# A change to a kernel

A Trainium2 kernel in raw Bass. Each change is traced through the code before it is run; then its result is given, and at the end why.

## The inputs

From the reference program:

~~~python
kernel_name = 'mk_cond_seq_d4_seqx_r4_98c09a'
~~~

The reference program's inputs, by name, type and shape:

~~~text
x: float32 [2, 1024, 256]
cond_1024: float32 [2, 256]
L0_cond_attention_weights: float32 [256, 16]
L0_cond_temperature: float32 [1, 1, 16]
L0_cond_values: float32 [256, 16, 64]
L0_cond_operator: float32 [1024, 256]
L0_cond_ff1: float32 [512, 256]
L0_cond_ff1_bias: float32 [1, 1, 256]
L0_cond_ff2: float32 [256, 256]
L0_cond_ff2_bias: float32 [1, 1, 256]
L0_cond_ln_gamma: float32 [256]
L0_cond_ln_beta: float32 [256]
L1_cond_norm1_w: float32 [256]
L1_cond_film1_w: float32 [256, 512]
L1_cond_film1_b: float32 [512]
L1_cond_q_w: float32 [256, 256]
L1_cond_q_b: float32 [256]
L1_cond_k_w: float32 [256, 256]
L1_cond_k_b: float32 [256]
L1_cond_v_w: float32 [256, 256]
L1_cond_v_b: float32 [256]
L1_cond_proj_w: float32 [256, 256]
L1_cond_proj_b: float32 [256]
L1_cond_norm2_w: float32 [256]
L1_cond_film2_w: float32 [256, 512]
L1_cond_film2_b: float32 [512]
L1_cond_mlp_w1: float32 [256, 1024]
L1_cond_mlp_b1: float32 [1024]
L1_cond_mlp_w2: float32 [1024, 256]
L1_cond_mlp_b2: float32 [256]
L2_cond_ln_g: float32 [256]
L2_cond_ln_b: float32 [256]
L2_cond_Wg: float32 [256, 256]
L2_cond_bg: float32 [256]
L2_cond_Wb: float32 [256, 256]
L2_cond_bb: float32 [256]
L2_cond_Wqkv: float32 [768, 256]
L2_cond_bqkv: float32 [768]
L2_cond_Wp: float32 [256, 256]
L2_cond_bp: float32 [256]
L2_cond_W1: float32 [1024, 256]
L2_cond_b1: float32 [1024]
L2_cond_W2: float32 [256, 1024]
L2_cond_b2: float32 [256]
L3_cond_W_ada: float32 [256, 256]
L3_cond_b_ada: float32 [256]
L3_cond_ln1_g: float32 [256]
L3_cond_ln1_b: float32 [256]
L3_cond_Wqkv: float32 [3072, 256]
L3_cond_qn_g: float32 [64]
L3_cond_qn_b: float32 [64]
L3_cond_kn_g: float32 [64]
L3_cond_kn_b: float32 [64]
L3_cond_Wout: float32 [256, 1024]
L3_cond_mlp_g: float32 [256]
L3_cond_mlp_b: float32 [256]
L3_cond_Wgate: float32 [8, 256]
L3_cond_fc1s: float32 [8, 1024, 256]
L3_cond_b1s: float32 [8, 1024]
L3_cond_fc2s: float32 [8, 256, 1024]
L3_cond_b2s: float32 [8, 256]
~~~

## The kernel

This version passes the check below. Parts that the changes do not touch are left out, as marked.

~~~python
from contextlib import ExitStack
import concourse.bass as bass
from concourse import mybir
F32 = mybir.dt.float32
BF16 = mybir.dt.bfloat16
F32R = mybir.dt.float32r
U32 = mybir.dt.uint32
I32 = mybir.dt.int32
ALU = mybir.AluOpType
ACT = mybir.ActivationFunctionType
AX = mybir.AxisListType
P = 128
B, S, D = 2, 1024, 256
T = B * S // P
TB = S // P
KF = D // P
C = 512
NC = B * S // C
TC = C // P
H = 16
# ... lines 21 to 23 left out
CT = CAP // P
class Semaphores:
    def __init__(self, nc):
        self.nc, self.held = nc, []
    def sem(self, name):
        self.held.append(self.nc.alloc_semaphore(name=name))
        return self.held[-1]
# ... lines 31 to 37 left out
    def __init__(self, nc, sems, name):
        self.nc, self.sems, self.name, self.ctx = nc, sems, name, ExitStack()
# ... lines 40 to 44 left out
    def sb(self, name, shape, dt=F32):
        return self.ctx.enter_context(self.nc.sbuf_tensor(f"{self.name}_{name}", shape, dt))
    def ps(self, name, shape=(P, C), dt=F32):
        return self.ctx.enter_context(self.nc.psum_tensor(f"{self.name}_{name}", list(shape), dt))
    def sem(self, name):
        return self.sems.sem(f"{self.name}_{name}")
# ... lines 51 to 54 left out
    def __init__(self, s, g, w, banks):
        self.g, self.w, self.banks, M = g, w, banks, self.M
        self.fw = [s.sb(f"film_w{i}", [P, KF, 2 * D]) for i in range(2)]
        self.fb = [s.sb(f"film_b{i}", [P, M]) for i in range(2)]
        self.nw = [s.sb(f"film_n{i}", [P, KF]) for i in range(2)]
        self.raw = s.sb("film_raw", [P, 2, M, B])
        self.loaded, self.summed, self.read, self.made = (s.sem(f"film_{n}") for n in ("loaded", "summed", "read", "made"))
    def sp_load(self, sp):
        w = self.w
        for kf in range(KF):
# ... lines 65 to 88 left out
                dve.tensor_scalar(g["gain"][:, i, k, :], raw[:, i, k, :], 1.0, nw[i][:, k:k + 1],
                                  ALU.add, ALU.mult).then_inc(self.made, 1)
                dve.tensor_copy(g["shift"][:, i, k, :], raw[:, i, KF + k, :]).then_inc(self.made, 1)
# ... lines 92 to 94 left out
    HD = 64
    def __init__(self, s, g, w2, w3, film, banks):
        self.g, self.w2, self.w3, self.film, self.banks = g, w2, w3, film, banks
# ... lines 98 to 107 left out
        self.steps = 0
    def sp_load(self, sp):
        g, w2, w3 = self.g, self.w2, self.w3
        for t_, src in ((self.wgT, w2["WgT"]), (self.wbT, w2["WbT"]), (self.waT, w3["WadaT"])):
            sp.dma_start(t_[:, :, :], src.rearrange("(k p) n -> p k n", p=P)).then_inc(self.loaded, 16)
        for t_, src in ((self.lg, w2["lng"]), (self.lb, w2["lnb"]), (self.bg, w2["bg"]), (self.bb, w2["bb"]),
                        (self.ba, w3["bada"]), (self.l1b, w3["l1b"]), (self.l1g, w3["l1g"])):
            sp.dma_start(t_[:, :], columns(src), allow_slow_non_contiguous=True).then_inc(self.loaded, 16)
        for t_, src in ((self.rlg, w2["lng"]), (self.rlb, w2["lnb"]), (self.rbg, w2["bg"]), (self.rbb, w2["bb"])):
# ... lines 117 to 121 left out
        for t_, src in ((g["mlpg"], w3["mlpg"]), (g["mlpb"], w3["mlpb"])):
# ... lines 123 to 152 left out
    def step(self, dve, ins):
        self.steps += 1
        ins.then_inc(self.step_, 1)
        dve.wait_ge(self.step_, self.steps)
# ... lines 157 to 167 left out
            self.step(dve, dve.tensor_scalar(g["shift3"][:, k, :], colb[:, (2 * KF + k) * B:(2 * KF + k + 1) * B],
                                             self.ba[:, k:k + 1], self.l1b[:, k:k + 1], ALU.add, ALU.add))
        dve.tensor_copy(g["gain3"][:, :, :], self.l1g[:, :].unsqueeze(2).broadcast_to([P, KF, B])).then_inc(self.read, 1)
# ... lines 171 to 190 left out
class CentredWeights:
    HD = 64
    NQ = 3 * H * 64
    def __init__(self, s, g, w):
        self.g, self.w = g, w
        self.raw = s.sb("centre_raw", [P, self.NQ])
        self.tree, self.mean = s.sb("centre_tree", [P, 2 * H, self.HD // 2]), s.sb("centre_mean", [P, 2 * H])
        self.sums = 0
        self.loaded, self.kept, self.totals, self.means, self.centred, self.rounded, self.rest = (
            s.sem(f"centre_{n}") for n in ("loaded", "kept", "totals", "means", "centred", "rounded", "rest"))
# ... lines 201 to 214 left out
        qk = self.raw[:, 0:2 * H * self.HD].rearrange("p (n d) -> p n d", d=self.HD)
        src, n = qk, self.HD // 2
# ... lines 217 to 233 left out
def layer0(nc, sems, g, x, w, w1, w2, w3, nt):
    EPS_ATT, EPS_LN = 1e-30, 1e-6
    FT = H * 64 // P
    with Stage(nc, sems, "l0") as s:
        X, xT = g["X"], g["xT"]
        aw = s.sb("aw", [P, KF, H])
        val = [s.sb(f"val_{n}", [P, KF, H * 64], F32R) for n in ("hi", "lo")]
        op = [s.sb(f"op_{n}", [P, FT, D], F32R) for n in ("hi", "lo")]
        ff1 = s.sb("ff1", [P, 2 * KF, D])
        ff1o = [s.sb(f"ff1o_{n}", [P, KF, D], F32R) for n in ("hi", "lo")]
        ff2 = s.sb("ff2", [P, KF, D])
        temp = s.sb("temp", [H, 1])
# ... lines 246 to 249 left out
        cp = [s.sb(f"csum_{n}", [P, KF, C], F32R) for n in ("hi", "lo")]
# ... lines 251 to 258 left out
        ap = [s.sb(f"aT_{n}", [P, 3, C], F32R) for n in ("hi", "lo")]
        oT = s.sb("oT", [P, KF, C])
        oTp = [s.sb(f"oT_{n}", [P, KF, C], F32R) for n in ("hi", "lo")]
# ... lines 262 to 264 left out
        st, mv, rstd = s.sb("st", [P, T, 6]), s.sb("mv", [P, T, 2]), s.sb("rstd", [P, T])
# ... lines 266 to 270 left out
        later = LaterGains(s, g, w2, w3, film, bank[6:8])
# ... lines 272 to 279 left out
        ahead, madei, xturned, xcopied, xcopied_a = (s.sem(n) for n in ("l1_weights", "ident_made", "x_turned", "x_copied", "x_copied_odd"))
        xloaded = [s.sem(f"x_loaded{c}") for c in range(NC)]
        scores = [bank[n] for n in (0, 1, 6, 7)]
        ident = g["ident"]
# ... lines 284 to 451 left out
            def score(c):
                pe.wait_ge(xcopied, c + 1)
                pe.wait_ge(xcopied_a, c + 1)
                for kf in range(KF):
                    mm = pe.matmul(scores[c][0:H, :], aw[:, kf, :], xT[:, kf, c * C:(c + 1) * C],
                                   start=kf == 0, stop=kf == KF - 1)
                mm.then_inc(atts, 1)
# ... lines 459 to 547 left out
        def _(dve):
            n_ch = [0]
            def step(ins):
                n_ch[0] += 1
                ins.then_inc(ch, 1)
                dve.wait_ge(ch, n_ch[0])
# ... lines 554 to 581 left out
            PIECES = 4
# ... lines 583 to 625 left out
            for c in range(NC):
# ... lines 627 to 661 left out
                for t in range(TC):
# ... lines 663 to 665 left out
                    to = X if c == NC - 1 else res
                    dve.tensor_tensor(to[:, tt, :], bank[4 + t // 2][:, (t % 2) * D:(t % 2 + 1) * D], res[:, tt, :],
# ... lines 668 to 678 stand in the diff
    OWN = 0
    def __init__(self, s, X, gain, shift, ident, banks, eps, mean=True, bufs=2, name="norm"):
        self.X, self.gain, self.shift, self.ident, self.banks = X, gain, shift, ident, banks
        self.eps, self.mean, self.bufs = eps, mean, bufs
        self.st, self.mv = s.sb(f"{name}_st", [P, T, 6]), s.sb(f"{name}_mv", [P, T, 2])
        self.rstd, self.sq = s.sb(f"{name}_rstd", [P, T]), s.sb(f"{name}_sq", [P, T])
        self.xn = s.sb(f"{name}_xn", [P, 2 * TC, D])
        self.out = s.sb(f"{name}_out", [P, bufs, KF, C])
        self.chain, self.inverse, self.root = s.sem(f"{name}_chain"), s.sem(f"{name}_inverse"), s.sem(f"{name}_root")
        self.normed, self.turned, self.ready = s.sem(f"{name}_normed"), s.sem(f"{name}_turned"), s.sem(f"{name}_ready")
        self.steps = 0
    def slot(self, c, t):
        return self.xn[:, (c % 2) * TC + t, :]
    def step(self, dve, ins):
        self.steps += 1
        ins.then_inc(self.chain, 1)
        dve.wait_ge(self.chain, self.steps)
    def dve_stats(self, dve, c):
        ts = slice(c * TC, (c + 1) * TC)
# ... lines 698 to 715 left out
    def act_root(self, act, c):
        act.wait_ge(self.inverse, c + 1 - self.OWN)
        ts = slice(c * TC, (c + 1) * TC)
        act.activation(self.rstd[:, ts], self.rstd[:, ts], ACT.Sqrt).then_inc(self.root, 1)
# ... lines 720 to 736 left out
        for kf in range(KF):
# ... lines 738 to 743 left out
        for kf in range(KF):
# ... lines 745 to 751 left out
    def __init__(self, sems, carry, X, eps, mean, name):
        self.X, self.eps, self.mean, self.bufs, self.steps = X, eps, mean, 2, 0
        at = self.SMALL
        self.xnA = carry[:, self.FIRST].rearrange("p (t d) -> p t d", d=D)
        self.st = carry[:, at:at + 6 * T].rearrange("p (t n) -> p t n", n=6)
        self.mv = carry[:, at + 6 * T:at + 8 * T].rearrange("p (t n) -> p t n", n=2)
        self.rstd, self.sq = carry[:, at + 8 * T:at + 9 * T], carry[:, at + 9 * T:at + 10 * T]
        self.chain, self.inverse, self.root, self.normed, self.turned, self.ready = (sems.sem(f"{name}_{n}") for n in (
            "chain", "inverse", "root", "normed", "turned", "ready"))
    def attach(self, s, gain, shift, ident, banks):
        self.gain, self.shift, self.ident, self.banks = gain, shift, ident, banks
        self.xnB = s.sb("norm_xn", [P, TC, D])
        self.out = s.sb("norm_out", [P, self.bufs, KF, C])
        return self
    def slot(self, c, t):
        return (self.xnB if c % 2 else self.xnA)[:, t, :]
# ... lines 768 to 772 left out
def layer1_qkv(nc, sems, g, w, norm):
    with Stage(nc, sems, "l1qkv") as s:
        full, vf = s.sb("qk", [P, 2 * KF, C]), s.sb("v", [P, TC, D])
        X = g["X"]
        wq, wk, wv = (g[f"l1_{n}"] for n in ("qw", "kw", "vw"))
        st, mv, rstd = s.sb("l0_st", [P, TC, 6]), s.sb("l0_mv", [P, TC, 2]), s.sb("l0_rstd", [P, TC])
# ... lines 779 to 782 left out
        nt = norm.attach(s, g["gain"][:, 0], g["shift"][:, 0], g["ident"], bank[0:2])
        chain0, inverse0, root0, gained0, done0 = (s.sem(f"l0_{n}") for n in ("chain", "inverse", "root", "gained", "done"))
        loaded, scaled, qks, qkc, vs, vc, qkh, qkl, vh, vl = (s.sem(n) for n in (
            "loaded", "bias_scaled", "qk_sum", "qk_copied", "v_sum", "v_copied", "qk_hi", "qk_lo", "v_hi", "v_lo"))
# ... lines 787 to 901 left out
        X, qp, kp, vp, ident = g["X"], g["qp"], g["kp"], g["vp"], g["ident"]
        wp, bp = s.sb("wp", [P, KF, D]), g["l1_bp"]
        prob = s.sb("prob", [P, 2, S])
        pT = [s.sb(f"pT_{n}", [P, 2, TB, C], F32R) for n in ("hi", "lo")]
        oT = g["l1_oT"]
        nmax, total, inv = (s.sb(n, [P, T]) for n in ("nmax", "total", "inv"))
        score = [s.ps(f"score{i}", (P, S)) for i in range(2)]
        ring = [s.ps(f"ring{i}") for i in range(2)]
        ob = [s.ps(f"out{i}") for i in range(KF)]
        (loaded, xbs, scores, maxes, exps, filled, his, emptied, outs, outc, inverse) = (s.sem(n) for n in (
            "loaded", "bias_added", "scores", "maxes", "exps", "ring_filled", "turned_hi", "ring_emptied", "out_sum",
            "out_copied", "inverse"))
        ahead = s.sem("mlp_weights")
# ... lines 915 to 1049 left out
def layer1_mlp(nc, sems, g, w, w2nd, norm, nxt):
    F = 4 * D // P
    with Stage(nc, sems, "l1mlp") as s:
        X = g["X"]
# ... lines 1054 to 1057 left out
        yp = [s.sb(f"y_{n}", [P, 2, F, C], F32R) for n in ("hi", "lo")]
        w1p = [s.sb(f"w1_{n}", [P, KF, 4 * D], F32R) for n in ("hi", "lo")]
        w2p = [s.sb(f"w2_{n}", [P, F, D], F32R) for n in ("hi", "lo")]
        xp = [s.sb(f"x_{n}", [P, 2, KF, C], F32R) for n in ("hi", "lo")]
        bank = [s.ps(f"bank{i}") for i in range(8)]
        nt = norm.attach(s, g["gain"][:, 1], g["shift"][:, 1], g["ident"], bank[0:2])
# ... lines 1064 to 1216 left out
    LAG = 3
    N = B * H
# ... lines 1219 to 1254 left out
        def store(n):
            sp.wait_ge(self.ocopied, n + 1)
            for c in range(2):
                sp.dma_start(self.out[n, :, c * C:(c + 1) * C],
                             self.osb[c * self.hd:(c + 1) * self.hd, n % 2, :]).then_inc(self.stored[n % 2], 16)
# ... lines 1260 to 1277 left out
        def score(g):
            n, t = divmod(g, TB)
            u = n % 2
            if t == 0:
                self.need(pe, self.loaded[u], (n // 2 + u) * 16 * self.LOADS)
            self.need(pe, self.exps, g - 1)
            for i, (x, y) in enumerate(PASSES):
                for c in range(2):
                    r = slice(c * self.hd, (c + 1) * self.hd)
                    mm = pe.matmul(self.score[t % 2][:, c * C:(c + 1) * C], self.Q[u][r, x, t * P:(t + 1) * P],
                                   self.K[u][r, y, :], start=i == 0, stop=i == 2)
            mm.then_inc(self.scores, 1)
# ... lines 1290 to 1373 left out
def load_pair(sp, tiles, parts, m, hd, loaded):
    (K, Q), (q, k) = tiles, parts
    for h in range(2):
        n, r = 2 * m + h, 64 * h
        sp.dma_start(Q[r:r + 2 * hd, :].bitcast(F32), q[n, :, :, :].rearrange("p d s -> (p d) s")).then_inc(loaded, 16)
        sp.dma_start(K[r + hd:r + 3 * hd, :].bitcast(F32), k[n, :, :, :].rearrange("p d s -> (p d) s")).then_inc(loaded, 16)
        sp.dma_start(Q[r + 2 * hd:r + 3 * hd, :].bitcast(F32), q[n, 0, :, :]).then_inc(loaded, 16)
        sp.dma_start(K[r:r + hd, :].bitcast(F32), k[n, 0, :, :]).then_inc(loaded, 16)
class NarrowPairs:
    LAG = 2
    N = B * H // 2
    SLOTS = 4
    EARLY = 2
    LOADS = 8
# ... lines 1388 to 1394 stand in the diff
        self.Q = self.Q + [s.sb("Q3", [P, S], F32R)]
        self.vs = s.sb("vs", [P, self.SLOTS, 2, TB, self.mw])
# ... lines 1397 to 1405 left out
        self.stored = [s.sem(f"stored{i}") for i in range(2)]
        (self.constants, self.staged, self.rowsums, self.maxes, self.high, self.split, self.turned, self.shifted,
         self.scores, self.exps, self.mixed, self.ocopied) = (s.sem(n) for n in (
# ... lines 1409 to 1414 stand in the diff
    def there(self, m):
# ... lines 1416 to 1421 stand in the diff
        def load(m):
            u = m % self.SLOTS
            self.need(sp, self.scores, 4 * TB * (m - self.SLOTS + 1))
            load_pair(sp, (self.K[u], self.Q[u]), (self.q, self.k), m, hd, self.loaded[u])
        def store(m):
            o = m % 2
            sp.wait_ge(self.ocopied, m + 1)
            for h in range(2):
                for c in range(2):
                    r = self.mw * (2 * h + c)
                    sp.dma_start(self.out[2 * m + h, :, c * C:(c + 1) * C], self.osb[r:r + hd, o, :]).then_inc(self.stored[o], 16)
            sp.dma_start(self.sums[2 * m:2 * m + 2, :].rearrange("a (c w) -> (a c) w", w=C),
                         self.osb[hd:P:self.mw, o, :]).then_inc(self.stored[o], 16)
        def place_shift(m):
            u = m % self.SLOTS
            sp.wait_ge(self.turned, m + 1)
            for h in range(2):
                for q in range(4):
# ... lines 1440 to 1445 stand in the diff
        for m in self.TURNS:
            if m == 3:
                self.side.sp_load(sp, 1)
                self.side.sp_load_rest(sp)
# ... lines 1450 to 1467 left out
        for u in range(2):
            sp.wait_ge(self.stored[u], 16 * self.STORES * self.N // 2)
    def pe_program(self, pe):
        def row(m, t, h, c):
            u, r = m % self.SLOTS, 64 * h
# ... lines 1473 to 1478 stand in the diff
            if c == 1:
                mm.then_inc(self.rowsums, 1)
        def ahead_of_scores(t, h, c):
# ... lines 1482 to 1491 stand in the diff
                      self.Q[u][r:r + self.SPLIT + 2, c * C:(c + 1) * C], start=True, stop=True).then_inc(self.scores, 1)
        def mix(m, k, part):
            g = TB * m + k
            if part == 0:
# ... lines 1496 to 1507 left out
        for m in self.TURNS:
            for k in range(TB):
                mr, tr = self.ahead(m, k)
                for phase in range(2):
                    for c in range(2):
# ... lines 1513 to 1530 stand in the diff
                mr, tr = self.ahead(m, k)
                if m == self.N - 3 and k == 2:
                    self.first.dve_inverse(dve, 0)
                if not self.there(mr):
# ... lines 1535 to 1540 left out
                if tr == TB - 1:
# ... lines 1542 to 1544 left out
                    parts = self.parts_nm[:, :].rearrange("p (h a t) -> p h a t", h=2, a=2)
# ... lines 1546 to 1551 left out
        temp = self.side.raw[:, 0:TC * D].rearrange("p (t d) -> p t d", d=D)
        temps = [lambda t: self.tokens.nt.slot(0, t), lambda t: temp[:, t, :]]
        for c in range(NC // B):
            self.first.dve_divide(dve, c)
        dve.wait_ge(self.first.xbs, T)
        for c in range(NC // B):
# ... lines 1558 to 1564 stand in the diff
    def act_program(self, act):
        def ocopy(m):
# ... lines 1567 to 1584 stand in the diff
    def pool_program(self, pool):
        for u in range(self.SLOTS):
            pool.memset(self.vs[:, u, :, :, :], 1.0 / self.vscale).then_inc(self.constants, 1)
        for m in range(self.N):
# ... lines 1589 to 1594 left out
            for h in range(2):
                ins = pool.tensor_copy(self.vs[:, m % self.SLOTS, h, :, 0:self.hd], self.V[:, 2 * m + h, :, :])
# ... lines 1597 to 1599 left out
def layer2_qkv(nc, sems, g, w, norm):
    HD = D // H
    with Stage(nc, sems, "l2qkv") as s:
        X, V, wT = g["X"], g["V2"], g["w2qkvT"]
        wv_ = wT[:, :].rearrange("p (k m c) -> p k c m", k=KF, c=3)
        bc, br = g["bc2"], g["br2"]
        full = s.sb("full", [P, 2, 4, C])
        hi, lo = s.sb("hi", [P, 2, 4, C], F32R), s.sb("lo", [P, 2, 4, C], F32R)
        ones, early = s.sem("k_ones"), s.sem("first_pairs")
        bank = [s.ps(f"bank{i}") for i in range(8)]
# ... lines 1610 to 1634 stand in the diff
            for u in range(NarrowPairs.SLOTS):
                for h in range(2):
                    pool.memset(g["l2K"][u][64 * h + 32:64 * h + 64, :].bitcast(F32), 1.0).then_inc(ones, 1)
                    pool.wait_ge(ones, 2 * u + h + 1)
        @block.scalar
        def _(act):
            nt.act_scale(act, 0)
            def qk(c):
# ... lines 1643 to 1682 left out
        def _(dve):
# ... lines 1684 to 1686 left out
            def split(c):
# ... lines 1688 to 1696 left out
                for t in range(TC):
                    dve.wait_ge(vs, c * 2 + t // 2 + 1)
                    dve.tensor_tensor(V[:, b * H:(b + 1) * H, (c * TC + t) % TB, :],
                                      bank[6 + t // 2][:, (t % 2) * D:(t % 2 + 1) * D].rearrange("p (h d) -> p h d", h=H),
                                      bv, ALU.add).then_inc(vc, 1)
            for c in range(NC):
# ... lines 1703 to 1711 stand in the diff
        def _(sp):
            heads.sp_program(sp)
# ... lines 1714 to 1725 left out
class HeadsToTokens:
    J = H * 64 // P
    PIECES, LOADS = J * D // C, 4
    def __init__(self, sems, g, out):
        self.out, self.raw, self.wT = out, g["o3T"], g["w3oT"]
        self.parts = [g["w3o_hi"], g["w3o_lo"]]
        self.loaded = [sems.sem(f"l3o_loaded{c}") for c in range(NC)]
        self.high, self.split = sems.sem("l3o_weights_hi"), sems.sem("l3o_weights_lo")
# ... lines 1734 to 1743 left out
def project_out(nc, sems, g, name, o):
    J, W = o.J, 32
# ... lines 1746 to 1849 left out
class ResultsL2:
    HD, J = D // H, KF
# ... lines 1852 to 1871 left out
    def pool_bias(self, pool):
        X = self.g["X"]
# ... lines 1874 to 1882 left out
    def dve_inverse(self, dve, b):
        sm = self.g["l2_sums"][:, b, :]
        dve.wait_ge(self.sl[b], 16)
        dve.reciprocal(sm, sm).then_inc(self.inverted[b], 1)
# ... lines 1887 to 1889 left out
    def sp_inverses(self, sp, b):
        sp.wait_ge(self.kept[b], 16)
        for c in range(b * NC // B, (b + 1) * NC // B):
# ... lines 1893 to 1895 left out
            for j in range(self.J):
                src = self.g["inverses"][b * H + j * n:b * H + (j + 1) * n, at:at + C]
                sp.dma_start(self.inv[:, c % (NC // B), j, :],
                             src.unsqueeze(1).broadcast_to([n, self.HD, C])).then_inc(self.inv_loaded[c], 16)
    def dve_divide(self, dve, c):
        dve.wait_ge(self.loaded[c], 16 * self.J)
        dve.wait_ge(self.inv_loaded[c], 16 * self.J)
        for j in range(self.J):
            o = self.piece(c, j)
            dve.tensor_tensor(o, o, self.inv[:, c % (NC // B), j, :], ALU.mult).then_inc(self.divided, 1)
# ... lines 1906 to 1912 stand in the diff
        self.rstd, self.var, self.tmp = (small[:, at + i * T:at + (i + 1) * T] for i in (8, 9, 10))
        self.outs, self.added, self.chain, self.inverse, self.root, self.scaled, self.shifted, self.done = (
            sems.sem(f"l2_{n}") for n in ("product", "added", "chain", "inverse", "root", "scaled", "shifted", "done"))
    def pe_out(self, pe, c, bank, t0, t1):
        J, wo = self.o.J, self.g["w2pT"]
        pe.wait_ge(self.o.divided, (c + 1) * J)
        for t in range(t0, t1):
            for jj in range(J):
                mm = pe.matmul(bank[:, t * D:(t + 1) * D], self.o.piece(c, jj)[:, t * P:(t + 1) * P],
                               wo[:, jj * D:(jj + 1) * D], start=jj == 0, stop=jj == J - 1)
            if t % 2 == 1:
                mm.then_inc(self.outs, 1)
    def step(self, dve, ins):
        self.steps += 1
        ins.then_inc(self.chain, 1)
        dve.wait_ge(self.chain, self.steps)
    def dve_residual(self, dve, c, bank):
        for t in range(TC):
            tt = c * TC + t
            dve.wait_ge(self.outs, tt // 2 + 1)
# ... lines 1933 to 1938 stand in the diff
        for i, t in enumerate(range(c * TC, (c + 1) * TC)):
            dve.wait_ge(self.chain, self.steps + i + 1)
# ... lines 1941 to 1956 stand in the diff
            dve.scalar_tensor_tensor(temp(t), self.X[:, tt, :], self.mv[:, tt, 0:1],
                                     self.g["rgain2"][:, tt // TB, :], ALU.subtract, ALU.mult).then_inc(self.scaled, 1)
    def pool_shift(self, pool, c):
        for t in range(c * TC, (c + 1) * TC):
# ... lines 1961 to 1985 stand in the diff
        b = c * C // S
        if c >= self.bufs:
            act.wait_ge(self.split, (c - self.bufs + 1) * KF)
# ... lines 1989 to 1993 left out
    def dve_split(self, dve, c):
        for kf in range(KF):
            dve.wait_ge(self.written, c * KF + kf + 1)
            dve.wait_ge(self.ready, c * KF + kf + 1)
            dve.tensor_tensor(self.parts[1][:, c % self.bufs, kf, :], self.out[:, c % self.bufs, kf, :],
                              self.parts[0][:, c % self.bufs, kf, :].bitcast(F32), ALU.subtract).then_inc(self.split, 1)
    def wait_split(self, eng, c):
# ... lines 2001 to 2019 stand in the diff
            "qk_sum", "qk_copied", "squared", "v_sum", "v_copied", "chain", "inverse", "root", "normed", "turned",
# ... lines 2021 to 2026 stand in the diff
            o.sp_results(sp, 1)
# ... lines 2028 to 2045 left out
        def _(pe):
            def turn(tt, i):
# ... lines 2048 to 2051 left out
                for j in range(8):
                    for h in range(2):
                        r = slice(h * P // 2, (h + 1) * P // 2)
                        mm = pe.transpose(tb[:, h * C + j * P // 2:h * C + (j + 1) * P // 2],
                                          xn[r, i * W + j * P:i * W + (j + 1) * P], ident[r, r])
                        if j == 7:
                            mm.then_inc(turned, 1)
# ... lines 2059 to 2065 stand in the diff
                    if tt >= 1 and half == 0:
                        if i < 2:
                            pe.wait_ge(squared, (tt - 1) * 2 + i + 1)
# ... lines 2069 to 2074 stand in the diff
                                           start=kf == 0 and p_ == 0, stop=kf == KF - 1 and p_ == 2)
                    if half:
# ... lines 2077 to 2094 left out
        def _(act):
# ... lines 2096 to 2101 left out
            for tt in range(T):
# ... lines 2103 to 2122 left out
                act.wait_ge(inverse, tt + 1)
                if tt == 0:
                    act.wait_ge(epsd, 1)
# ... lines 2126 to 2135 stand in the diff
        @block.vector
        def _(dve):
            n = [0]
            def step(ins):
                n[0] += 1
                ins.then_inc(ch, 1)
                dve.wait_ge(ch, n[0])
            def scaled(tt, i):
                dve.wait_ge(turned, 2 * (2 * tt + i + 1))
                if tt >= 1:
                    dve.wait_ge(los, 2 * (tt - 1) + i + 1)
# ... lines 2147 to 2157 stand in the diff
                    nt.dve_split(dve, LATER[tt])
                dve.wait_ge(squared, (tt + 1) * 2)
                dve.tensor_reduce(ss[:, u, :], sq[:, :].rearrange("p (n d) -> p n d", d=HD), AX.X, ALU.add).then_inc(inverse, 1)
                if tt >= 1:
                    scaled(tt - 1, 1)
                dve.wait_ge(root, tt + 1)
                step(dve.reciprocal(rstd[:, u, :], rstd[:, u, :]))
# ... lines 2165 to 2196 stand in the diff
                    pool.wait_ge(his, 2 * tt + i + 1)
                    pool.tensor_tensor(lo[:, i, :], full[:, i, :], hi[:, i, :].bitcast(F32), ALU.subtract).then_inc(los, 1)
class ExpertWeights:
    F = 4 * D // P
    QW = 4
    def __init__(self, nc, sems, sb, w):
        self.w = w
        F = self.F
        self.n1, self.n2 = sb("moe_n1", [P, 2, KF * 4 * D]), sb("moe_n2", [P, 2, F * D])
        self.w1T = [sb(f"moe_w1T_{n}", [P, 2, KF * 4 * D], F32R) for n in ("hi", "lo")]
        self.w2T = [sb(f"moe_w2T_{n}", [P, 2, F * D], F32R) for n in ("hi", "lo")]
        self.loaded = [[sems.sem(f"moe_w{m + 1}_loaded{i}") for i in range(2)] for m in range(2)]
        self.high = [sems.sem(f"moe_w{m + 1}_hi") for m in range(2)]
        self.split = [sems.sem(f"moe_w{m + 1}_lo") for m in range(2)]
# ... lines 2211 to 2230 left out
def layer3_experts(nc, sems, g, w, out, ew):
    VALS = 6
# ... lines 2233 to 2494 left out
            def step(ins):
                n[0] += 1
                ins.then_inc(ch, 1)
                dve.wait_ge(ch, n[0])
# ... lines 2499 to 2634 left out
def build(nc, d, out):
# ... lines 2636 to 2641 left out
    with ExitStack() as always:
        def sb(ctx, name, shape, dt=F32):
            g[name] = ctx.enter_context(nc.sbuf_tensor(name, shape, dt))
# ... lines 2645 to 2663 left out
        with ExitStack() as layer2:
# ... lines 2665 to 2689 left out
            with ExitStack() as weights3:
# ... lines 2691 to 2693 left out
                with Semaphores(nc) as sems:
                    with ExitStack() as qkv3:
                        sb(qkv3, "w3hi", [P, KF * 3 * H * 64], F32R)
                        sb(qkv3, "w3lo", [P, KF * 3 * H * 64], F32R)
                        with ExitStack() as c:
                            sb(c, "V2", [P, B * H, TB, D // H])
                            sb(c, "n4", [P, TC * D + 22 * T])
                            with ExitStack() as pairs:
# ... lines 2702 to 2704 left out
                                g["l2Q"] = [g["l2Q0"], g["l2Q1"], g["k3first"][:, :, :].rearrange("p a c -> p (a c)")]
                                layer2_qkv(nc, sems, g, w[2], norm3)
                                first = ResultsL2(sems, g, o2, w[2])
# ... lines 2708 to 2714 stand in the diff
                        sb(weights3, name, shape, dt)
                    o = HeadsToTokens(sems, g, o3)
                    heads_stage(nc, sems, g, "l3h", Heads, g["q3k3"], g["v3"], o3, 64, 1.0, lambda s: o,
# ... lines 2718 to 2739 left out
~~~

## The check

Each version is built for the chip and then run in the instruction-level simulator with its race detector on. The run must end, and the outputs must be finite and agree with the reference within bounds. A version can fail by a data race, a semaphore race, a deadlock, NaN or inf, wrong values, a read of memory that it has not written, or a refusal by the build. The simulator fills memory that was never written with NaN and refuses most reads of bytes that still belong to an earlier tile.

## Change 1, to the kernel above

~~~diff
--- before.py
+++ after.py
@@ -668,11 +668,11 @@
                                       ALU.add).then_inc(f2d, 1)
 def dve_inverse_root(dve, y, v, tmp, step, last):
     step(dve.tensor_scalar(y.bitcast(I32), v.bitcast(I32), -0.5, 1597463007.0, ALU.mult, ALU.add))
-    for i in range(4):
+    for i in range(3):
         step(dve.tensor_tensor(tmp, y, y, ALU.mult))
         step(dve.scalar_tensor_tensor(tmp, tmp, -0.5, v, ALU.mult, ALU.mult))
         ins = dve.scalar_tensor_tensor(y, tmp, 1.5, y, ALU.add, ALU.mult)
-        if i < 3:
+        if i < 2:
             step(ins)
     ins.then_inc(last, 1)
 class NormTurn:
@@ -1388,7 +1388,7 @@
     STORES = 5
     SPLIT = 48
     OUT = 5
-    def __init__(self, s, parts, V, out, ident, hd, vscale, tiles, pending):
+    def __init__(self, s, parts, V, out, ident, hd, vscale, tiles, pending, later):
         self.V, (self.out, self.sums), self.hd, self.vscale = V, out, hd, vscale
         self.mw = 32
         (self.K, self.Q), self.pending = tiles, pending
@@ -1409,6 +1409,7 @@
              "v_constants", "v_staged", "row_scores", "maxima", "maxima_hi", "maxima_lo", "maxima_turned",
              "shift_in_stack", "scores", "exps", "mixed", "out_copied"))
         self.q, self.k = parts
+        self.last_store, self.second_pair = later
     def need(self, eng, sem, value):
         if value > 0:
             eng.wait_ge(sem, value)
@@ -1416,6 +1417,8 @@
         return 0 <= m < self.N
     def ahead(self, m, k):
         return (m + 1, k + 4) if k < 4 else (m + 2, k - 4)
+    def part(self, mr, phase, i):
+        return (1 - phase, i, 2 * phase + i) if mr < self.N else (1 - i, phase, 2 * phase + i)
     TURNS = range(-2, B * H // 2 + 1)
     def sp_program(self, sp):
         hd = self.hd
@@ -1440,6 +1443,7 @@
                     r, row = 32 * q + h * 2 * TB, 64 * h + self.SPLIT
                     sp.dma_start(self.Q[u][row:row + 2, :].bitcast(F32).rearrange("a (t q w) -> a t q w", t=TB, q=4)[:, :, q, :],
                                  self.shift[r:r + 2 * TB, :]).then_inc(self.shifted, 16)
+        self.last_store(sp)
         for sem, value in self.pending:
             sp.wait_ge(sem, value)
         self.side.sp_load(sp, 0)
@@ -1473,6 +1477,8 @@
             if c == 0:
                 if t == 0:
                     self.need(pe, self.loaded[u], (m // self.SLOTS + (u >= self.EARLY)) * 16 * self.LOADS)
+                    if m == 1:
+                        pe.wait_ge(self.second_pair, 2 * 16 * self.LOADS)
                 self.need(pe, self.maxes, (TB * m + t) * 2 + h - 1)
             mm = pe.matmul(self.rowb[h][:, c * C:(c + 1) * C], self.Q[u][r:r + self.SPLIT, t * P:(t + 1) * P],
                            self.K[u][r:r + self.SPLIT, c * C:(c + 1) * C], start=True, stop=True)
@@ -1482,10 +1488,10 @@
             r = 64 * h
             pe.matmul(self.score[2 - 2 * h][:, :], self.Q[0][r:r + self.SPLIT, t * P:(t + 1) * P],
                       self.K[0][r:r + self.SPLIT, c * C:(c + 1) * C], start=True, stop=True)
-        def score(m, k, h, c):
+        def score(m, k, h, c, place):
             u, r = m % self.SLOTS, 64 * h
-            v = 4 * (TB * m + k) + 2 * (1 - h) + c
-            if k == 0 and h == 1 and c == 0:
+            v = 4 * (TB * m + k) + place
+            if k == 0 and place == 0:
                 pe.wait_ge(self.shifted, 8 * 16 * (m + 1))
             self.need(pe, self.exps, v - 2)
             pe.matmul(self.score[v % 3][:, :], self.K[u][r:r + self.SPLIT + 2, k * P:(k + 1) * P],
@@ -1513,18 +1519,19 @@
                         if self.there(mr):
                             row(mr, tr, phase, c)
                         if self.there(m):
-                            score(m, k, 1 - phase, c)
+                            score(m, k, *self.part(mr, phase, c))
                         elif m < 0 and self.there(mr):
                             ahead_of_scores(tr, 1 - phase, c)
                     mine, kk = (m, k - self.LAG) if k >= self.LAG else (m - 1, k - self.LAG + TB)
                     if self.there(mine) and (phase == 0 or 0 < kk < TB - 1):
                         mix(mine, kk, phase)
-                early = TB * (m - self.N + 2) + k - self.OUT
-                if 0 <= early < 4 * NC // B and early % 2 == 0:
-                    c, half = divmod(early // 2, 2)
-                    if half == 0:
-                        pe.wait_ge(self.maxes, 2 * TB * self.N)
-                    self.tokens.pe_out(pe, c, self.rowb[c], 2 * half, 2 * half + 2)
+                step = TB * (m - self.N + 2) + k - self.OUT
+                if step == 0:
+                    pe.wait_ge(self.maxes, 2 * TB * self.N)
+                if 0 <= step < 2:
+                    self.tokens.pe_out(pe, 0, self.rowb[0], 2 * step, 2 * step + 2)
+                elif 2 <= step < 6:
+                    self.tokens.pe_out(pe, 1, self.rowb[1], step - 2, step - 1)
     def dve_program(self, dve):
         for m in self.TURNS:
             for k in range(TB):
@@ -1558,7 +1565,7 @@
             self.tokens.dve_residual(dve, c, self.rowb[c])
             self.tokens.dve_stats(dve, c)
             self.tokens.dve_centre(dve, c, temps[c])
-            self.tokens.dve_finish(dve, c, temps[c])
+            self.tokens.dve_finish(dve, c, range(TC), temps[c])
             self.tokens.dve_normed_in(dve, c)
             if c == 0:
                 self.tokens.nt.dve_norm(dve, 0)
@@ -1567,18 +1574,22 @@
             act.wait_ge(self.mixed, TB * (m + 1))
             self.need(act, self.stored[m % 2], 16 * self.STORES * (m // 2))
             act.activation(self.osb[:, m % 2, :], self.ob[:, :], ACT.Copy).then_inc(self.ocopied, 1)
+        for sem, value in self.pending:
+            act.wait_ge(sem, value)
         for m in self.TURNS:
             for k in range(TB):
                 g = TB * m + k
-                for h in (1, 0):
-                    if h == 0 and k == self.LAG - 1 and self.there(m - 1):
+                mr, tr = self.ahead(m, k)
+                for phase in range(2):
+                    if phase == 1 and k == self.LAG - 1 and self.there(m - 1):
                         ocopy(m - 1)
                     if not self.there(m):
                         continue
-                    for c in range(2):
-                        v = 4 * g + 2 * (1 - h) + c
+                    for i in range(2):
+                        h, c, place = self.part(mr, phase, i)
+                        v = 4 * g + place
                         act.wait_ge(self.scores, v + 1)
-                        if h == 1 and c == 0:
+                        if place == 0:
                             self.need(act, self.mixed, g - 3)
                         act.activation(self.pT[:, g % 4, h, c * C:(c + 1) * C], self.score[v % 3][:, :],
                                        ACT.Exp).then_inc(self.exps, 1)
@@ -1610,25 +1621,30 @@
         nt = norm.attach(s, g["gain2"], g["shift2"], g["ident"], bank[0:2])
         sums, fulls, his, los, stored, vs, vc = (s.sem(n) for n in (
             "qk_sum", "qk_full", "qk_hi", "qk_lo", "stored", "v_sum", "v_copied"))
+        def store(sp, c):
+            b, at = c * C // S, c * C % S
+            for n in range(4):
+                qk, m = divmod(n, KF)
+                for part, (src, made) in enumerate(((hi, his), (lo, los))):
+                    sp.wait_ge(made, c * 4 + n + 1)
+                    h0 = b * H + m * (P // HD)
+                    sp.dma_start(g["q2k2"][qk][h0:h0 + P // HD, part, :, at:at + C],
+                                 src[:, c % 2, n, :].bitcast(F32)).then_inc(stored, 16)
+        g["l2_last_store"] = lambda sp: store(sp, NC - 1)
+        g["l2_second_pair"] = early
         block = s.block()
         @block.sync
         def _(sp):
             for c in range(NC):
-                b, at = c * C // S, c * C % S
                 if c >= 2:
                     m = c - 2
                     sp.wait_ge(ones, 2 * (m + 1))
                     load_pair(sp, (g["l2K"][m], g["l2Q"][m]), g["q2k2"], m, HD, early)
-                for n in range(4):
-                    qk, m = divmod(n, KF)
-                    for part, (src, made) in enumerate(((hi, his), (lo, los))):
-                        sp.wait_ge(made, c * 4 + n + 1)
-                        h0 = b * H + m * (P // HD)
-                        sp.dma_start(g["q2k2"][qk][h0:h0 + P // HD, part, :, at:at + C],
-                                     src[:, c % 2, n, :].bitcast(F32)).then_inc(stored, 16)
-                if c + 1 < NC:
+                if c < NC - 1:
+                    store(sp, c)
+                if c + 1 == NC // B:
                     sp.wait_ge(stored, (c + 1) * 8 * 16)
-            sp.wait_ge(early, 2 * 8 * 16)
+            sp.wait_ge(early, 8 * 16)
         g["l2_pending"] = [(stored, NC * 8 * 16)]
         @block.gpsimd
         def _(pool):
@@ -1703,9 +1719,9 @@
                 if c + 2 < NC:
                     nt.dve_norm(dve, c + 2)
                 split(c)
-def heads_stage(nc, sems, g, name, form, parts, V, out, hd, vscale, side, tiles, pending, first=None, tokens=None):
+def heads_stage(nc, sems, g, name, form, parts, V, out, hd, vscale, side, tiles, pending, first=None, tokens=None, later=()):
     with Stage(nc, sems, name) as s:
-        heads = form(s, parts, V, out, g["ident"], hd, vscale, tiles, pending)
+        heads = form(s, parts, V, out, g["ident"], hd, vscale, tiles, pending, *later)
         heads.side, heads.first, heads.tokens = side(s), first, tokens
         block = s.block()
         @block.sync
@@ -1906,7 +1922,8 @@
 class TokensL2:
     EPS, AT = 1e-5, TC * D + 11 * T
     def __init__(self, sems, g, o, nt):
-        self.g, self.o, self.nt, self.X, self.steps = g, o, nt, g["X"], 0
+        self.g, self.o, self.nt, self.X, self.steps, self.product_count, self.done_count = g, o, nt, g["X"], 0, 0, 0
+        self.products, self.done_pool = sems.sem("l2_products"), sems.sem("l2_done_by_pool")
         small, at = g["n4"], self.AT
         self.st = small[:, at:at + 6 * T].rearrange("p (t n) -> p t n", n=6)
         self.mv = small[:, at + 6 * T:at + 8 * T].rearrange("p (t n) -> p t n", n=2)
@@ -1933,6 +1950,9 @@
             dve.tensor_tensor(self.X[:, tt, :], bank[:, t * D:(t + 1) * D], self.X[:, tt, :], ALU.add).then_inc(self.added, 1)
     def dve_stats(self, dve, c):
         cs = slice(c * TC, (c + 1) * TC)
+        if c >= self.nt.OWN:
+            self.steps = dve_moments(dve, self.st, self.mv, self.X, c, self.chain, self.steps, self.inverse, self.added)
+            return
         for t in range(c * TC, (c + 1) * TC):
             dve.wait_ge(self.added, t + 1)
             dve.bn_stats(self.st[:, t, :], self.X[:, t, :]).then_inc(self.chain, 1)
@@ -1941,16 +1961,16 @@
             dve.bn_aggr(self.mv[:, t, :], self.st[:, t, :]).then_inc(self.chain, 1)
         self.steps += 2 * TC
         dve.wait_ge(self.chain, self.steps)
-        to = self.var if c < self.nt.OWN else self.rstd
-        self.step(dve, dve.tensor_scalar(to[:, cs], self.mv[:, cs, 1], self.EPS, None, ALU.add))
-        if c < self.nt.OWN:
-            dve_inverse_root(dve, self.rstd[:, cs], self.var[:, cs], self.tmp[:, cs], lambda ins: self.step(dve, ins), self.root)
-        else:
-            dve.reciprocal(self.rstd[:, cs], self.rstd[:, cs]).then_inc(self.inverse, 1)
+        self.step(dve, dve.tensor_scalar(self.var[:, cs], self.mv[:, cs, 1], self.EPS, None, ALU.add))
+        dve_inverse_root(dve, self.rstd[:, cs], self.var[:, cs], self.tmp[:, cs], lambda ins: self.step(dve, ins), self.root)
     def act_root(self, act, c):
         cs = slice(c * TC, (c + 1) * TC)
         act.wait_ge(self.inverse, c + 1 - self.nt.OWN)
-        act.activation(self.rstd[:, cs], self.rstd[:, cs], ACT.Sqrt).then_inc(self.root, 1)
+        act.activation(self.rstd[:, cs], self.mv[:, cs, 1], ACT.Sqrt, bias=self.nt.eps_tile[:, 0:1]).then_inc(self.root, 1)
+    def dve_inverse(self, dve, c):
+        cs = slice(c * TC, (c + 1) * TC)
+        dve.wait_ge(self.root, c + 1)
+        self.step(dve, dve.reciprocal(self.rstd[:, cs], self.rstd[:, cs]))
     def dve_centre(self, dve, c, temp):
         for t in range(TC):
             tt = c * TC + t
@@ -1961,25 +1981,66 @@
             pool.wait_ge(self.scaled, t + 1)
             pool.tensor_tensor(self.X[:, t, :], self.X[:, t, :], self.g["rshift2"][:, t // TB, :],
                                ALU.add).then_inc(self.shifted, 1)
-    def dve_finish(self, dve, c, temp):
+    def pool_finish(self, pool, c, ts, temp):
+        made = self.product_count
+        for t in ts:
+            pool.wait_ge(self.scaled, c * TC + t + 1)
+            pool.tensor_scalar(temp(t), temp(t), self.rstd[:, c * TC + t:c * TC + t + 1], 1.0,
+                               ALU.mult, ALU.mult).then_inc(self.products, 1)
+        self.product_count += len(ts)
+        for i, t in enumerate(ts):
+            tt = c * TC + t
+            pool.wait_ge(self.products, made + i + 1)
+            pool.wait_ge(self.shifted, tt + 1)
+            pool.tensor_tensor(self.X[:, tt, :], temp(t), self.X[:, tt, :], ALU.add).then_inc(self.done_pool, 1)
+    def dve_finish(self, dve, c, ts, temp):
         dve.wait_ge(self.root, c + 1)
-        for t in range(TC):
+        for t in ts:
             tt = c * TC + t
             dve.wait_ge(self.scaled, tt + 1)
             dve.wait_ge(self.shifted, tt + 1)
             dve.scalar_tensor_tensor(self.X[:, tt, :], temp(t), self.rstd[:, tt:tt + 1], self.X[:, tt, :],
                                      ALU.mult, ALU.add).then_inc(self.done, 1)
+            self.done_count += 1
     def dve_normed_in(self, dve, c):
-        dve.wait_ge(self.done, (c + 1) * TC)
+        dve.wait_ge(self.done, self.done_count)
+        if (c + 1) * TC > self.done_count:
+            dve.wait_ge(self.done_pool, (c + 1) * TC - self.done_count)
         self.nt.dve_stats(dve, c)
+def dve_moments(dve, st, mv, X, c, chain, steps, made, added=None):
+    ts = range(c * TC, (c + 1) * TC)
+    for t in ts:
+        if added is not None:
+            dve.wait_ge(added, t + 1)
+        dve.bn_stats(st[:, t, :], X[:, t, :]).then_inc(chain, 1)
+    for i, t in enumerate(ts):
+        dve.wait_ge(chain, steps + i + 1)
+        dve.bn_aggr(mv[:, t, :], st[:, t, :]).then_inc(made if i == TC - 1 else chain, 1)
+    return steps + 2 * TC - 1
 class NormTurnParts(CarriedNorm):
     SMALL, OWN = TC * D, 2
     def __init__(self, sems, carry, X, eps, mean, name):
         super().__init__(sems, carry, X, eps, mean, name)
         self.tmp = carry[:, self.SMALL + 10 * T:self.SMALL + 11 * T]
         self.written, self.split = sems.sem(f"{name}_written"), sems.sem(f"{name}_split")
-    def attach(self, s, gain, shift, ident, banks):
+    def dve_stats(self, dve, c):
+        if c < self.OWN:
+            super().dve_stats(dve, c)
+        else:
+            self.steps = dve_moments(dve, self.st, self.mv, self.X, c, self.chain, self.steps, self.inverse)
+    def act_root(self, act, c):
+        act.wait_ge(self.inverse, c + 1 - self.OWN)
+        ts = slice(c * TC, (c + 1) * TC)
+        act.activation(self.rstd[:, ts], self.mv[:, ts, 1], ACT.Sqrt, bias=self.eps_tile[:, 0:1]).then_inc(self.root, 1)
+    def dve_norm(self, dve, c):
+        if c >= self.OWN:
+            ts = slice(c * TC, (c + 1) * TC)
+            dve.wait_ge(self.root, c + 1)
+            self.step(dve, dve.reciprocal(self.rstd[:, ts], self.rstd[:, ts]))
+        super().dve_norm(dve, c)
+    def attach(self, s, gain, shift, ident, banks, eps_tile):
         super().attach(s, gain, shift, ident, banks)
+        self.eps_tile = eps_tile
         self.parts = [s.sb(f"norm_{n}", [P, self.bufs, KF, C], F32R) for n in ("hi", "lo")]
         return self
     def act_scale(self, act, c):
@@ -2001,19 +2062,19 @@
         eng.wait_ge(self.split, (c + 1) * KF)
 def layer3_qkv(nc, sems, g, w, o, l2, norm):
     HD, W = 64, H * 64
-    OUT, LATER = {1: 2, 5: 3}, {2: 1, 6: 2, 10: 3}
+    OUT, LATER = {1: 2, 5: 3}, {2: 1, 7: 2, 11: 3}
     with Stage(nc, sems, "l3qkv") as s:
         X, wp, ident = g["X"], (g["w3hi"], g["w3lo"]), g["ident"]
         tb = s.ps("turns", (P, W))
         sumb = [s.ps(f"{n}_sum", (P, W)) for n in ("q", "k", "v")]
-        nt = norm.attach(s, g["gain3"], g["shift3"], ident, [tb[:, kf * C:(kf + 1) * C] for kf in range(KF)])
+        heps = s.sb("head_eps", [P, 1])
+        nt = norm.attach(s, g["gain3"], g["shift3"], ident, [tb[:, kf * C:(kf + 1) * C] for kf in range(KF)], heps)
         qk = s.sb("qk", [P, 2, 2 * W])
         hi, lo = s.sb("hi", [P, 2, W], F32R), s.sb("lo", [P, 2, W], F32R)
         spare = g["V2"][:, :, :, :].rearrange("p n t d -> p (n t d)")
         vsb, sq = [s.sb("v", [P, W])[:, :], spare[:, 2 * W:3 * W]], spare[:, 0:2 * W]
         xn = s.sb("xn", [P, 2 * W])
         ss, rstd = s.sb("ss", [P, 2, 2 * H]), s.sb("rstd", [P, 2, 2 * H])
-        heps = s.sb("head_eps", [P, 1])
         full = s.sb("full", [P, 2, W])
         early = s.sem("first_head")
         (sums, copied, squared, vs, vc, ch, inverse, root, normed, turned, fulls, his, los) = (s.sem(n) for n in (
@@ -2021,6 +2082,8 @@
             "full", "hi", "lo"))
         epsd = s.sem("head_eps")
         stored, vstored = [s.sem(f"stored{i}") for i in range(2)], [s.sem(f"v_stored{i}") for i in range(2)]
+        def temp(c):
+            return lambda t: nt.slot(c, t)
         block = s.block()
         @block.sync
         def _(sp):
@@ -2059,7 +2122,7 @@
             nt.pe_turn(pe, 0)
             for tt in range(T):
                 c, t = divmod(tt, TC)
-                if t == 0:
+                if t == 0 and c > 0:
                     nt.wait_split(pe, c)
                 for j in range(6):
                     i, half = divmod(j, 2)
@@ -2069,6 +2132,8 @@
                         else:
                             pe.wait_ge(vc, tt)
                     for kf in range(KF):
+                        if tt == 0 and j == 0:
+                            pe.wait_ge(nt.split, kf + 1)
                         for p_, (x, y) in enumerate(PASSES):
                             mm = pe.matmul(sumb[i][:, half * C:(half + 1) * C], nt.parts[x][:, c % 2, kf, t * P:(t + 1) * P],
                                            wp[y][:, (kf * 6 + j) * C:(kf * 6 + j + 1) * C],
@@ -2126,10 +2191,10 @@
                 act.activation(rstd[:, tt % 2, :], ss[:, tt % 2, :], ACT.Sqrt, bias=heps[:, 0:1], scale=1.0 / HD).then_inc(root, 1)
                 if tt >= 1:
                     round_hi(tt - 1, 1)
-                if tt in OUT:
-                    l2.act_root(act, OUT[tt])
-                if tt - 3 in OUT:
-                    nt.act_root(act, OUT[tt - 3])
+                if tt - 1 in OUT:
+                    l2.act_root(act, OUT[tt - 1])
+                if tt - 4 in OUT:
+                    nt.act_root(act, OUT[tt - 4])
             for i in range(2):
                 round_hi(T - 1, i)
         g["l3_pending"] = [(stored[i], T * 32) for i in range(2)] + [(vstored[i], T // 2 * 16) for i in range(2)]
@@ -2147,11 +2212,11 @@
                 dve.tensor_scalar(full[:, i, :].rearrange("p (j h q) -> p j h q", j=8, h=2),
                                   tb[:, :].rearrange("p (h j q) -> p j h q", h=2, j=8), g["headln"][:, 2 * i:2 * i + 1],
                                   g["headln"][:, 2 * i + 1:2 * i + 2], ALU.mult, ALU.add).then_inc(fulls, 1)
-            def temp(c):
-                return lambda t: nt.slot(c, t)
             nt.dve_norm(dve, 1)
             o.dve_inverse(dve, 1)
             nt.dve_split(dve, 0)
+            for c in range(NC // B, NC):
+                o.dve_divide(dve, c)
             for tt in range(T):
                 u = tt % 2
                 if tt in LATER:
@@ -2165,32 +2230,30 @@
                 dve.tensor_tensor(xn[:, :].rearrange("p (n d) -> p n d", d=HD),
                                   qk[:, u, :].rearrange("p (n d) -> p n d", d=HD),
                                   rstd[:, u, :].unsqueeze(2).broadcast_to([P, 2 * H, HD]), ALU.mult).then_inc(normed, 1)
-                if tt == 0:
-                    o.dve_divide(dve, 2)
                 if tt + 1 in OUT:
                     l2.dve_residual(dve, OUT[tt + 1], sumb[2])
                 scaled(tt, 0)
-                if tt == 3:
-                    o.dve_divide(dve, 3)
                 for a, c in OUT.items():
-                    if tt == a - 1:
+                    if tt == a:
                         l2.dve_stats(dve, c)
-                    if tt == a:
+                    if tt == a + 1:
                         dve.wait_ge(nt.turned, (c - 1) * KF)
+                        l2.dve_inverse(dve, c)
                         l2.dve_centre(dve, c, temp(c))
-                    if tt == a + 1:
-                        l2.dve_finish(dve, c, temp(c))
                     if tt == a + 2:
+                        l2.dve_finish(dve, c, range(0, TC // 2), temp(c))
+                    if tt == a + 3:
                         l2.dve_normed_in(dve, c)
-                    if tt == a + 3:
+                    if tt == a + 4:
                         nt.dve_norm(dve, c)
             scaled(T - 1, 1)
         @block.gpsimd
         def _(pool):
             pool.memset(heps[:, :], 1e-5).then_inc(epsd, 1)
             for tt in range(T):
-                if tt - 1 in OUT:
-                    l2.pool_shift(pool, OUT[tt - 1])
+                if tt - 2 in OUT:
+                    l2.pool_shift(pool, OUT[tt - 2])
+                    l2.pool_finish(pool, OUT[tt - 2], range(TC // 2, TC), temp(OUT[tt - 2]))
                 for i in range(2):
                     if tt >= 1:
                         pool.wait_ge(stored[i], tt * 32)
@@ -2708,7 +2771,8 @@
                                 norm4 = NormTurnParts(sems, g["n4"], g["X"], 1e-5, True, "l3qkv_norm")
                                 tokens = TokensL2(sems, g, first, norm4)
                                 heads_stage(nc, sems, g, "l2h", NarrowPairs, g["q2k2"], g["V2"], o2, D // H, D ** -0.5,
-                                            lambda s: CentredWeights(s, g, w[3]), (g["l2K"], g["l2Q"]), g["l2_pending"], first, tokens)
+                                            lambda s: CentredWeights(s, g, w[3]), (g["l2K"], g["l2Q"]), g["l2_pending"], first, tokens,
+                                            ((g["l2_last_store"], g["l2_second_pair"]),))
                             layer3_qkv(nc, sems, g, w[3], first, tokens, norm4)
                     for name, shape, dt in (("o3T", [P, 2, H * 64 // P, C], F32), ("w3o_hi", [P, H * 64 // P * D], F32R),
                                             ("w3o_lo", [P, H * 64 // P * D], F32R)):
~~~

### Trace

1. The hunks in order:
 - `dve_inverse_root`: Newton trips 4 to 3.
 - `NarrowPairs.__init__`: takes `later`, stored as `last_store, second_pair`.
 - `part`: new order of (h, c, place) where `mr >= N`.
 - SP: `self.last_store(sp)` before the `pending` waits.
 - PE `row`: wait on `second_pair` for m == 1. PE `score`: `place`. PE `pe_out`: new steps on `rowb[0]`, `rowb[1]`.
 - ACT: waits on `pending`; the exp loop follows `part`.
 - `layer2_qkv`: `store` becomes a function, chunk 3's store moves to the heads stage, `stored` is waited once, and the last `early` wait drops from 256 to 128.
 - `heads_stage`: passes `later`.
 - `TokensL2`, `dve_moments`, `NormTurnParts`: new moments, a root taken as Sqrt(var + eps) and then a reciprocal, and `pool_finish` with `products`, `done_pool`.
 - `layer3_qkv`: LATER, `heps` made earlier, divides moved forward, l2 phases one trip later.
 - `build`: passes the pair of new values.

2. Newton. The bit guess is off by about 3.4%. Each trip gives about 1.5 e²: 1.8e-3, 4.7e-6, 3e-11. Three trips suffice for fp32. The guard `i < 2` leaves the last instruction to increment `last`. Closed.

3. `part`. For `mr < N`: phase 0 gives (1,0,0), (1,1,1); phase 1 gives (0,0,2), (0,1,3), the old order. For `mr >= N`: (1,0,0), (0,0,1), (1,1,2), (0,1,3). PE and ACT compute the same `mr`, so bank `v % 3` and the pT target agree. Could `mix` read h=1, c=1 before its exp, now third? At trip g+2, phase 0, the last score is v = 4(g+2)+1 with a wait for exps at v-2 = 4g+7, so group g is whole. For g=126, mixed at m=16, the last score 511 waited for 509 = 4·126+5. For g=127, the deciding wait is in left-out lines of `mix`. ACT's slot wait `mixed, g - 3` sits on place 0, the first exp in either order. Closed as far as printed.

4. `pe_out`. N=16, so step 0 is m=14, k=5, after the last row (15,7) at m=14, k=3. The wait for maxes 256 releases `rowb`. Steps 0 and 1 do tiles 0-1 and 2-3 of chunk 0; steps 2 to 5 do one tile each of chunk 1, with `outs` raised on odd t. Tiles 0-1 fill 512 fp32, one bank, and DVE's residual waits for the pair, so its read never meets PE in that bank. Chunk 1 now needs `divided` = 4 at m=14, k=7; DVE divides both chunks in succession, before it waits on `xbs`. No cycle in the printed lines.

5. `last_store` reads `hi`, `lo` after their stage has released them. Was that so before? The old version issued the same store but never waited for it in that stage; `stored` 512 was left in `pending`. The in-flight window into the heads stage already existed, and SP still waits on `pending` right after issue. ACT now waits too. Which heads tensors lie on those bytes is not printed; no new finding rests on it.

6. The `early` count. One `load_pair` issues four DMAs per h, eight in all, so 8·16 = 128 on `early`. With NC=4, pair 0 is issued at c=2 and pair 1 at c=3. What does SP wait for between them? At c=2, `store(sp, 2)` waits on `his`, `los`. The test `if c + 1 == NC // B` is true only for c=1, so there is no stored wait. At c=3, `sp.wait_ge(ones, 4)` concerns K's memsets. None of these waits on `early`. So up to 256 increments are outstanding when `sp.wait_ge(early, 8 * 16)` runs.

7. Can pair 1's increments help that wait to 128? Both pairs raise the same semaphore from the SP queue. The Trainium skill, on DMA bandwidth and descriptors, says completion is not FIFO per issuing engine, and that two DMAs in flight sharing one semaphore let a wait pass before the earlier one has landed. For example, seven DMAs of pair 0 (112) and one of pair 1 (16) make 128. The old line waited for `2 * 8 * 16`, the whole, which no mixture could meet early.

8. Does something else protect pair 0? In the heads stage, `row(0, 0, h, 0)` calls `self.need(pe, self.loaded[0], (0 + 0) * 16 * 8)`, a value of 0, which `need` skips. The new `second_pair` wait for 256 applies only to m == 1. `ahead_of_scores` also reads Q[0] and K[0] without another wait. So pair 0's landing rests on the ambiguous 128 alone. The wait is a semaphore race, and the reads behind it may be stale. This one does not close.

9. The `stored` count. Chunk 0 and chunk 1 stores (128 each) are now both in flight, since the wait after c=0 is gone; SP waits for 256 after c=1, which is the whole so far. Chunk 2 reuses slot 0 of `hi` and `lo`, and the wait guarding that, if it is for 128, would be ambiguous in the same way. The writers stand in left-out lines, so this remains a suspicion. `load_pair` of batch 0 reads chunks 0 and 1, covered by 256.

10. `dve_moments`. bn_stats raises chain four times, bn_aggr three times, the last aggr raises `inverse`: 2·TC-1 = 7 on chain, as returned. ACT waits only on the last aggr; VectorE is a strict FIFO by the Trainium skill's queue depths, and all aggrs are on it. `dve_inverse` then steps chain to base+8. `heps` is memset by Pool and ACT waits `epsd` at tt=0, ahead of any `act_root`. Closed.

11. `pool_finish`. Products go to `temp(t)` in SBUF, with rstd ordered by DVE's chain wait ahead of `scaled`. `done_count` is 8 after the heads stage, 10 after chunk 2, so `done_pool` is waited to 12-10 = 2; for chunk 3, 12 and 4. `nt.dve_norm` rewrites the slot only after that. Closed.

12. Trips for chunk 2: residual tt=0, stats 1, ACT root at tt=2, centre 2, Pool at its tt=3, finish 3, normed-in 4, norm 5 with ACT root at tt=5, split at 7, use at tt=8. At tt=3 DVE's finish waits on Pool, which needs lo(2,1), from ACT's round of (2,1), fed by `scaled(2,1)` earlier in the same DVE trip. No cycle. PE's split waits at tt=0 run kf+1 = 1, 2 and cover later j.

13. Weighing: the one printed fault is step 7, a wait for 128 with 256 increments unordered in flight, met in every build at the end of the l2qkv stage. Step 9 may add another of the same kind, even earlier. Data reads behind it could be stale, but the ambiguous wait comes first. Some doubt stays over whether the detector treats one queue's DMAs as ordered. The forecast is a semaphore race.

Verdict before the run: it fails with a semaphore race (chance of passing: 27 in 100).

### Result

The version failed with a semaphore race.

~~~text
SemaphoreRace: DVE (I-5031) waits for semaphore $124 l2qkv_stored >= 128, which can be met by SP (I-4678) (incremented it to 16), SP (I-4680) (incremented it to 32), SP (I-4682) (incremented it to 48), SP (I-4684) (incremented it to 64), SP (I-4686) (incremented it to 80), SP (I-4688) (incremented it to 96), SP (I-4690) (incremented it to 112), SP (I-4692) (incremented it to 128) and also by SP (I-4694) (incremented it to 144), SP (I-4696) (incremented it to 160), SP (I-4698) (incremented it to 176), SP (I-4700) (incremented it to 192), SP (I-4702) (incremented it to 208), SP (I-4704) (incremented it to 224), SP (I-4706) (incremented it to 240), SP (I-4708) (incremented it to 256): on hardware the wait may pass after either.
~~~

## Trying a fix

The message shows DVE waiting for `l2qkv_stored` >= 128 while sixteen SP increments, to 256, may be outstanding. `store` raises `stored` eight times by 16 per chunk, and `if c + 1 == NC // B:` now waits only after chunk 1. Chunk 0's eight and chunk 1's eight therefore mix. The DVE wait is in left-out lines, likely guarding `hi` and `lo` slot reuse. A repair must order chunk 1's stores after chunk 0's increments; the SP wait is the printed place, and later removed waits can stay removed. Step 9 suspected this. Step 6's slip is the same: `early` is awaited at 128 while pair 1 can add another 128, and the increments of SP's DMAs are not ordered by their queue. Pair 1 needs its own semaphore, with PE waiting for its 128.

~~~diff
--- before.py
+++ after.py
@@ -1479,5 +1479,5 @@
                     self.need(pe, self.loaded[u], (m // self.SLOTS + (u >= self.EARLY)) * 16 * self.LOADS)
                     if m == 1:
-                        pe.wait_ge(self.second_pair, 2 * 16 * self.LOADS)
+                        pe.wait_ge(self.second_pair, 16 * self.LOADS)
                 self.need(pe, self.maxes, (TB * m + t) * 2 + h - 1)
             mm = pe.matmul(self.rowb[h][:, c * C:(c + 1) * C], self.Q[u][r:r + self.SPLIT, t * P:(t + 1) * P],
@@ -1617,5 +1617,5 @@
         full = s.sb("full", [P, 2, 4, C])
         hi, lo = s.sb("hi", [P, 2, 4, C], F32R), s.sb("lo", [P, 2, 4, C], F32R)
-        ones, early = s.sem("k_ones"), s.sem("first_pairs")
+        ones, early, second = s.sem("k_ones"), s.sem("first_pairs"), s.sem("second_pair")
         bank = [s.ps(f"bank{i}") for i in range(8)]
         nt = norm.attach(s, g["gain2"], g["shift2"], g["ident"], bank[0:2])
@@ -1632,5 +1632,5 @@
                                  src[:, c % 2, n, :].bitcast(F32)).then_inc(stored, 16)
         g["l2_last_store"] = lambda sp: store(sp, NC - 1)
-        g["l2_second_pair"] = early
+        g["l2_second_pair"] = second
         block = s.block()
         @block.sync
@@ -1640,8 +1640,8 @@
                     m = c - 2
                     sp.wait_ge(ones, 2 * (m + 1))
-                    load_pair(sp, (g["l2K"][m], g["l2Q"][m]), g["q2k2"], m, HD, early)
+                    load_pair(sp, (g["l2K"][m], g["l2Q"][m]), g["q2k2"], m, HD, (early, second)[m])
                 if c < NC - 1:
                     store(sp, c)
-                if c + 1 == NC // B:
+                if c + 1 <= NC // B:
                     sp.wait_ge(stored, (c + 1) * 8 * 16)
             sp.wait_ge(early, 8 * 16)
~~~

SP now waits for 128 before chunk 1's stores and for 256 before chunk 2's, so a wait for either count has every later increment ordered after its own. Pair 0 fills `early` to exactly 128 and pair 1 fills `second` to 128, so neither wait is ambiguous. One more semaphore is a small risk. Chunk 3's store from released `hi` and `lo`, and the new layer 3 order, remain untested and could hide a second fault. Chance of passing: 73 in 100.

The patched version passed the check.

The run confirms that the `stored` race is gone; the patched version was not run on a chip. The patch cures the fault: SP issues `store(sp, 1)` only after chunk 0's 128. That gives up the overlap of those stores. The `early` split was not tested alone, so no run shows that it is needed; steps 6 to 8 argue it from the printed lines. "later removed waits can stay removed": only one stays removed, for 384 after c = 2. What DVE's wait guards remains a guess at left-out lines. "A repair must order chunk 1's stores after chunk 0's increments" is too strict: a semaphore per slot would be another cure, but its waiters are left out.

## Why change 1 failed

The deciding rule is in the Trainium skill on DMA: completion is not FIFO per issuing engine, and two in-flight DMAs sharing a semaphore can fill the count early. In the passing kernel, `if c + 1 < NC:` also held after c = 0, and SP's wait there kept the two batches apart. A chip could be harmed too, if DVE's wait guards the reuse of a slot: a store still reading that slot could send overwritten data to `q2k2` (not run).

The trace in hindsight. The forecast was right, but it rested on another wait. Step 7 decided it with `early`; the message names `stored`, which step 9 had as a suspicion, resting on left-out lines.

The result settles step 9's "if it is for 128" and step 13's doubt about one queue's DMAs: the checker does not take their increments as ordered.

Step 7's own fault was not reached in a run. The patched version lacks it: `(early, second)[m]` gives each pair its own semaphore, each waited to 128.

Steps 3 and 5 left points open on left-out lines; the patched version passed with those lines as they were.

To carry over. When a change drops a wait between batches of DMAs that raise one semaphore, or lowers the count of a wait on it, check every engine's partial-count wait on that semaphore: a later batch can help to meet the count unless its increments are ordered after the wait or after the increments that the wait counts.
